# A change to a kernel

A Trainium2 kernel in Tile. Each change is traced through the code before it is run; then its result is given, and at the end why.

## The inputs

From the reference program:

~~~python
kernel_name = 'mk_conv_attn_hybrid_d2_conv_nhwc256_362c03'
~~~

The reference program's inputs, by name, type and shape:

~~~text
x: float32 [1, 64, 64, 256]
L0_conv_W1: float32 [256, 256, 1, 1]
L0_conv_W3: float32 [256, 256, 3, 3]
L0_conv_W5: float32 [256, 256, 5, 5]
L0_conv_Wdw: float32 [768, 1, 3, 3]
L0_conv_Wproj: float32 [256, 256, 1, 1]
L0_conv_temperature: float32 [8, 1, 1]
L1_attn_in_proj_w: float32 [2, 1024, 256]
L1_attn_conv_w: float32 [2, 512, 4]
L1_attn_conv_b: float32 [2, 512]
L1_attn_x_proj_w: float32 [2, 48, 512]
L1_attn_dt_proj_w: float32 [2, 512, 16]
L1_attn_dt_proj_b: float32 [2, 512]
L1_attn_A_log: float32 [2, 512, 16]
L1_attn_Dp: float32 [2, 512]
L1_attn_out_proj_w: float32 [2, 256, 512]
L1_attn_ln_g: float32 [256]
L1_attn_ln_b: float32 [256]
L1_attn_w1: float32 [512, 256]
L1_attn_b1: float32 [512]
L1_attn_w2: float32 [256, 512]
L1_attn_b2: float32 [256]
L1_ffn_Wr: float32 [256, 8]
L1_ffn_br: float32 [8]
L1_ffn_W1: float32 [8, 256, 512]
L1_ffn_b1: float32 [8, 512]
L1_ffn_W2: float32 [8, 512, 256]
L1_ffn_b2: float32 [8, 256]
L1_ffn_gamma: float32 [256]
L1_ffn_beta: float32 [256]
~~~

## The kernel

This version passes the check below. Parts that the changes do not touch are left out, as marked.

~~~python
from contextlib import ExitStack
import concourse.bass as bass
import concourse.tile as tile
from concourse import mybir
from concourse._compat import with_exitstack
from concourse.masks import make_identity
FP = mybir.dt.float32
BF = mybir.dt.bfloat16
I32 = mybir.dt.int32
U32 = mybir.dt.uint32
AF = mybir.ActivationFunctionType
ALU = mybir.AluOpType
AX = mybir.AxisListType
PSUM = bass.MemoryType.PSUM
DRAM = bass.MemoryType.DRAM
P = 128
H = W = 64
NT = H * W
C = 256
CT = C // P
N = 512
NCH = NT // N
NB = NT // P
ROWS = N // W
NE = 8
FF = 512
FT = FF // P
DI = 512
# ... lines 29 to 35 stand in the diff
_FIELDS = [("wdw", 54), ("temp", 2)]
for _d in range(2):
    _FIELDS += [(f"convw{_d}", 16), (f"convb{_d}", 4), (f"dtb{_d}", 4), (f"dp{_d}", 4), (f"alog{_d}", 64)]
_FIELDS += [("lng", 2), ("lnb", 2), ("b1", 4), ("b2", 2), ("wr", 16), ("gamma", 2), ("beta", 2), ("br", 8), ("heads", 8)]
COLS = {}
_at = 0
for _name, _n in _FIELDS:
    COLS[_name] = (_at, _at + _n)
    _at += _n
NCOLS = _at
def step(gen, n=1):
    for _ in range(n):
        if gen is None or next(gen, StopIteration) is StopIteration:
            return False
    return True
def drain(gen):
# ... lines 52 to 59 stand in the diff
        self.gmat = pool.tile([P, P], FP, name="gmat")
        nc.sync.dma_start(out=self.gmat, in_=gmat)
        self.ident = pool.tile([P, P], FP, name="ident")
        make_identity(nc, self.ident)
        self.mean_mat = pool.tile([P, P], FP, name="mean_mat")
# ... lines 65 to 74 stand in the diff
        nc.tensor.matmul(ps, cx.mean_mat, src[:, t, :], start=t == 0, stop=t == CT - 1)
    yield
# ... lines 77 to 83 stand in the diff
    for t in range(CT):
# ... lines 85 to 94 stand in the diff
    RB = 16
    BN = RB * W
    with ExitStack() as ctx:
        one = ctx.enter_context(tc.tile_pool(name="a_one", bufs=1))
        wp = ctx.enter_context(tc.tile_pool(name="a_w", bufs=7))
        padp = ctx.enter_context(tc.tile_pool(name="a_pad", bufs=2))
        accp = ctx.enter_context(tc.tile_pool(name="a_acc", bufs=3))
        sm = ctx.enter_context(tc.tile_pool(name="a_sm", bufs=2))
        pcv = ctx.enter_context(tc.tile_pool(name="a_pcv", bufs=4, space=PSUM))
        pms = ctx.enter_context(tc.tile_pool(name="a_pms", bufs=4, space=PSUM))
        xs = [kS[:, t, :].rearrange("p (h w) -> p h w", w=W) for t in range(CT)]
        for t in range(CT):
            for half in range(2):
                nc.sync.dma_start(
                    out=kS[:, t, 2048 * half : 2048 * half + 2048],
                    in_=xT[P * t : P * t + P, 2048 * half : 2048 * half + 2048],
                )
        def load_w(wk, co, ks):
            tiles = []
            for dy in range(ks):
                w_t = wp.tile([P, CT, ks, P], FP, name="w", tag="w")
                nc.sync.dma_start(out=w_t, in_=wk[co, dy])
                tiles.append(w_t)
            return tiles
# ... lines 119 to 128 left out
        for t in range(CT):
            stats = sm.tile([P, NCH, 6], FP, name="stats", tag="stats")
            for c in range(NCH):
# ... lines 132 to 135 left out
        ps = pms.tile([P, N], FP, name="ps", tag="ps")
        nc.tensor.matmul(ps[:, 0:CT], cx.gmat, mv[:, :, 0], start=True, stop=True)
        nc.vector.tensor_copy(gmean, ps[:, 0:CT])
        dm = one.tile([P, CT], FP, name="dm")
        nc.vector.tensor_tensor(dm, mv[:, :, 0], gmean, ALU.subtract)
        nc.vector.tensor_tensor(dm, dm, dm, ALU.mult)
        nc.vector.tensor_tensor(dm, dm, mv[:, :, 1], ALU.add)
        ps = pms.tile([P, N], FP, name="ps", tag="ps")
        nc.tensor.matmul(ps[:, 0:CT], cx.gmat, dm, start=True, stop=True)
        nc.scalar.activation(grstd, ps[:, 0:CT], AF.Sqrt, bias=cx.eps)
        nc.vector.reciprocal(grstd, grstd)
        for r in range(0, H, 16):
            for t in range(CT):
                nc.vector.tensor_scalar(
                    xpad[:, t, 2 + r : 18 + r, 2 : W + 2], xs[t][:, r : r + 16, :],
                    gmean[:, t : t + 1], grstd[:, t : t + 1], ALU.subtract, ALU.mult,
# ... lines 152 to 159 left out
        def conv_rows(wt, ks, pad, c):
# ... lines 161 to 173 left out
            nc.scalar.copy(pad[:, 1 + ROWS * c : 1 + ROWS * c + ROWS, 1 : W + 1], ps)
        def depthwise(pad, ch, b, acc):
            dst = acc.rearrange("p (h w) -> p h w", w=W)
            for tap in range(9):
                dy, dx = divmod(tap, 3)
                src = pad[:, RB * b + dy : RB * b + dy + RB, dx : dx + W]
                w_ap = cx.col("wdw", 9 * ch + tap)
                if tap == 0:
                    nc.vector.tensor_scalar(dst, src, w_ap, None, ALU.mult)
                else:
                    nc.vector.scalar_tensor_tensor(dst, src, w_ap, dst, ALU.mult, ALU.add)
        def finish_v(acc, t, b):
            for g in range(0, BN // P, 4):
                ps = pms.tile([P, 4, P], FP, name="ps", tag="ps")
                for i in range(4):
                    nc.tensor.transpose(ps[:, i, :], acc[:, P * (g + i) : P * (g + i + 1)], cx.ident)
                kb = b * (BN // P) + g
                nc.scalar.copy(vT[:, kb : kb + 4, P * t : P * t + P], ps)
# ... lines 192 to 195 left out
        def finish_qk(acc, t, b, is_q):
            for j in range(BN // N):
                a = acc[:, N * j : N * j + N]
                sq = sm.tile([P, N], FP, name="sq", tag="sq")
                nc.scalar.activation(sq, a, AF.Square)
                ps = pms.tile([P, N], FP, name="ps", tag="ps")
                nc.tensor.matmul(ps, blk32, sq, start=True, stop=True)
                rn = sm.tile([P, N], FP, name="rn", tag="rn")
                nc.vector.tensor_scalar(rn, ps, 1e-24, None, ALU.max)
                nc.scalar.activation(rn, rn, AF.Sqrt)
                nc.vector.reciprocal(rn, rn)
                if is_q:
                    nc.vector.scalar_tensor_tensor(a, a, temp[:, t : t + 1], rn, ALU.mult, ALU.mult)
                else:
                    nc.vector.tensor_tensor(a, a, rn, ALU.mult)
            nc.sync.dma_start(out=(qd if is_q else kd)[t][:, BN * b : BN * b + BN], in_=acc)
        pending = []
        for kind, wk, ks in (("q", w1, 1), ("k", w3, 3), ("v", w5, 5)):
            for t in range(CT):
# ... lines 215 to 218 left out
                for c in range(NCH):
# ... lines 220 to 223 left out
                    while done < H // RB and (RB * done + RB < ROWS * (c + 1) or c == NCH - 1):
# ... lines 225 to 230 left out
                        if kind == "v":
                            pending.append(lambda acc=acc, t=t, b=b: finish_v(acc, t, b))
                        else:
                            pending.append(lambda acc=acc, t=t, b=b, q=kind == "q": finish_qk(acc, t, b, q))
# ... lines 235 to 237 left out
def attention_phase(cx, xT, wproj, qd, kS, vT, x1d, ud):
    nc, tc = cx.nc, cx.tc
    with ExitStack() as ctx:
        one = ctx.enter_context(tc.tile_pool(name="b_one", bufs=1))
        qp = ctx.enter_context(tc.tile_pool(name="b_q", bufs=2))
        ep = ctx.enter_context(tc.tile_pool(name="b_e", bufs=6))
        sm = ctx.enter_context(tc.tile_pool(name="b_sm", bufs=2))
        op = ctx.enter_context(tc.tile_pool(name="b_o", bufs=2))
        tl = ctx.enter_context(tc.tile_pool(name="b_tl", bufs=1))
# ... lines 247 to 259 left out
        def project(c, oT):
# ... lines 261 to 271 left out
            x1 = tl.tile([P, CT, N], FP, name="x1", tag="x1")
# ... lines 273 to 279 left out
        behind = None
        q_next = load_q(0)
        for c in range(NCH):
# ... lines 283 to 286 left out
            for t in range(CT):
# ... lines 288 to 300 left out
                last = None
                for kb in range(NB):
# ... lines 303 to 316 left out
                    last = (kb, es)
# ... lines 318 to 325 left out
                nc.vector.tensor_tensor(oT[:, t, :], o, rs, ALU.mult)
            drain(behind)
            behind = project(c, oT)
        drain(behind)
def general_attention_phase(cx, xT, wproj, over, qs, qd, kd, vd, md, x1d, ud):
    nc, tc = cx.nc, cx.tc
    with tc.tile_pool(name="g_q", bufs=2) as pool:
        for t in range(CT):
            q_t = pool.tile([P, NT], FP, name="q", tag="q")
            nc.sync.dma_start(out=q_t, in_=qs[t])
            nc.vector.tensor_scalar(q_t, q_t, over[:, t : t + 1], None, ALU.mult)
            nc.sync.dma_start(out=qd[t], in_=q_t)
    with ExitStack() as ctx:
        one = ctx.enter_context(tc.tile_pool(name="g_one", bufs=1))
        kbp = ctx.enter_context(tc.tile_pool(name="g_kb", bufs=1))
        ep = ctx.enter_context(tc.tile_pool(name="g_e", bufs=4))
        sm = ctx.enter_context(tc.tile_pool(name="g_sm", bufs=2))
        tl = ctx.enter_context(tc.tile_pool(name="g_tl", bufs=1))
        psc = ctx.enter_context(tc.tile_pool(name="g_psc", bufs=2, space=PSUM))
        pav = ctx.enter_context(tc.tile_pool(name="g_pav", bufs=2, space=PSUM))
        pmx = ctx.enter_context(tc.tile_pool(name="g_pmx", bufs=1, space=PSUM))
        wpj = one.tile([P, CT, C], FP, name="wpj")
        nc.sync.dma_start(out=wpj, in_=wproj)
        oT = one.tile([P, CT, NT], FP, name="oT")
        vT = one.tile([P, NB, C], FP, name="vT")
# ... lines 351 to 363 left out
        def rows(p, h):
            r = 64 * (p % 2) + 32 * h
            return slice(r, r + 32)
        def load_pair(p):
            i = p % 2
            for h in range(2):
                nc.sync.dma_start(out=kz[i][64 * h : 64 * h + 32, :], in_=kd[p // 2][rows(p, h), :])
# ... lines 371 to 373 left out
        def maxima(p):
# ... lines 375 to 378 left out
            def load_q(c):
                for h in range(2):
                    nc.gpsimd.dma_start(
                        out=qb[c % 3][64 * h : 64 * h + 32, h, :], in_=qd[p // 2][rows(p, h), N * c : N * c + N]
                    )
            load_q(0)
            for b in range(NB):
                if b % 4 == 0 and b // 4 + 1 < NCH:
                    load_q(b // 4 + 1)
                part = sm.tile([P, 2, NCH], FP, name="part", tag="part")
                for kc in range(NCH):
# ... lines 390 to 396 left out
                    if kc == NCH - 1:
                        nc.vector.tensor_reduce(nmx[:, :, b : b + 1], part, AX.X, ALU.max, negate=True)
                    yield
            ps = pmx.tile([P, 2, N], FP, name="mx", tag="mx")
            nc.tensor.transpose(ps[0:64, 0, 0:P], nmx.rearrange("p h b -> p (h b)"), cx.ident)
# ... lines 402 to 404 left out
            yield
        def project(c):
            xr = tl.tile([P, CT, N], FP, name="xr", tag="xr")
            nc.sync.dma_start(out=xr, in_=xT[:, N * c : N * c + N].rearrange("(t p) n -> p t n", p=P))
            yield
            ps = pmx.tile([P, 2, N], FP, name="mx", tag="mx")
            for co in range(CT):
                for t in range(CT):
                    nc.tensor.matmul(
                        ps[:, co, :], wpj[:, t, P * co : P * co + P], oT[:, t, N * c : N * c + N],
                        start=t == 0, stop=t == CT - 1,
                    )
            yield
            x1 = tl.tile([P, CT, N], FP, name="x1", tag="x1")
            nc.vector.tensor_tensor(x1, xr, ps, ALU.add)
            nc.sync.dma_start(out=x1d[c], in_=x1)
            yield
            u = tl.tile([P, CT, N], FP, name="u", tag="u")
            yield from layer_norm(cx, tl, lambda: pmx.tile([P, 2, N], FP, name="mx", tag="mx")[:, 0, :], x1, u)
            nc.sync.dma_start(out=ud[c], in_=u)
            yield
        def load_qx(p, c):
            q_t = qx[c % 3]
            for h in range(2):
                nc.sync.dma_start(
                    out=q_t[64 * h : 64 * h + 32, h, :], in_=qd[p // 2][rows(p, h), N * c : N * c + N]
# ... lines 431 to 435 left out
        drain(maxima(0))
        behind = None
        for p in range(4):
            if p < 3:
                behind = maxima(p + 1)
            kz_p, va_p = kz[p % 2], va[p % 2]
            load_qx(p, 0)
            for c in range(NCH):
                if c + 1 < NCH:
# ... lines 445 to 453 left out
                last = None
                for kb in range(NB):
# ... lines 456 to 459 left out
                        )
                    e = ep.tile([P, 2, N], FP, name="e", tag="e")
                    nc.scalar.activation(e, ps, AF.Exp)
                    if last is not None:
                        weigh(*last)
                    last = (kb, e)
                    step(behind)
                weigh(*last)
                rs = sm.tile([P, N], FP, name="rs", tag="rs")
                for h in range(2):
                    nc.vector.reciprocal(rs[64 * h : 64 * h + 32, :], av[64 * h + 32 : 64 * h + 64, :])
                    nc.vector.tensor_tensor(
                        oT[rows(p, h), p // 2, N * c : N * c + N],
                        av[64 * h : 64 * h + 32, :], rs[64 * h : 64 * h + 32, :], ALU.mult,
                    )
                if p == 3:
# ... lines 476 to 499 stand in the diff
                lst.append(t_)
            a = one.tile([P, ET * DS], FP, name=f"aneg{d}")
            nc.scalar.activation(a, cx.col(f"alog{d}", 0, ET * DS), AF.Exp)
            nc.vector.tensor_scalar(a, a, -1.0, None, ALU.mult)
            aneg.append(a)
# ... lines 505 to 701 stand in the diff
        one = ctx.enter_context(tc.tile_pool(name="d_one", bufs=1))
        io = ctx.enter_context(tc.tile_pool(name="d_io", bufs=3))
        hp = ctx.enter_context(tc.tile_pool(name="d_h", bufs=2))
        tl = ctx.enter_context(tc.tile_pool(name="d_tl", bufs=2))
        pmm = ctx.enter_context(tc.tile_pool(name="d_pmm", bufs=4, space=PSUM))
        po = ctx.enter_context(tc.tile_pool(name="d_po", bufs=2, space=PSUM))
        pln = ctx.enter_context(tc.tile_pool(name="d_pln", bufs=2, space=PSUM))
        mean = one.tile([P, CT], FP, name="mean")
        nc.vector.tensor_reduce(mean, usum, AX.X, ALU.add)
        mrep = one.tile([P, CT, P], FP, name="mrep")
        nc.vector.tensor_scalar(mrep, mean[:, :, None].to_broadcast([P, CT, P]), 1.0 / NT, None, ALU.mult)
        ps = pln.tile([P, N], FP, name="ln", tag="ln")
        for t in range(CT):
            nc.tensor.matmul(
                ps[:, 0:NE], mrep[:, t, :], cx.col("wr", NE * t, NE), start=t == 0, stop=t == CT - 1
            )
        logits = one.tile([P, NE], FP, name="logits")
        nc.vector.tensor_tensor(logits, ps[:, 0:NE], cx.col("br", 0, NE), ALU.add)
        def softmax(x, nm):
            nmax = one.tile([P, 1], FP, name=f"nmax{nm}")
            nc.vector.tensor_reduce(nmax, x, AX.X, ALU.max, negate=True)
            ex = one.tile([P, NE], FP, name=f"ex{nm}")
            nc.scalar.activation(ex, x, AF.Exp, bias=nmax)
            tot = one.tile([P, 1], FP, name=f"tot{nm}")
            nc.vector.tensor_reduce(tot, ex, AX.X, ALU.add)
            nc.vector.reciprocal(tot, tot)
            nc.vector.tensor_scalar(ex, ex, tot, None, ALU.mult)
            return ex
        rw = softmax(logits, 0)
        load = one.tile([P, NE], FP, name="load")
        nc.vector.tensor_scalar(load, rw, float(NT), None, ALU.mult)
# ... lines 733 to 736 left out
        nc.vector.reciprocal(cut, cut)
        nc.vector.tensor_scalar(cut, cut, CAPACITY, None, ALU.mult)
        nc.vector.tensor_tensor(cut, cut, rw, ALU.mult)
# ... lines 740 to 747 left out
        nc.vector.tensor_tensor(den, top[:, 1:2], top[:, 0:1], ALU.subtract)
        nc.scalar.activation(tw[:, 1:2], den, AF.Exp)
        nc.vector.tensor_scalar(den, tw[:, 1:2], 1.0, None, ALU.add)
        nc.vector.reciprocal(den, den)
        nc.vector.tensor_scalar(tw, tw, den, None, ALU.mult)
# ... lines 753 to 758 left out
        nc.vector.tensor_scalar(rowf, rowf, float(P), lanef, ALU.mult, ALU.add)
        w1s, w2s, b1s = [], [], []
        b2s = one.tile([P, CT], FP, name="b2s")
        for k in range(2):
            row = one.tile([P, 1], U32, name=f"row{k}")
            nc.vector.tensor_copy(row, rowf[:, k : k + 1])
            ew = one.tile([P, EXPERT_ROW], FP, name=f"ew{k}")
            nc.gpsimd.indirect_dma_start(
                out=ew, out_offset=None, in_=experts, in_offset=bass.IndirectOffsetOnAxis(ap=row, axis=0)
            )
            a, b, c = 2 * FF, 2 * FF + 4 * C, 2 * FF + 4 * C + FT
            w2k = one.tile([P, FT, C], FP, name=f"w2k{k}")
            nc.vector.tensor_scalar(
                w2k, ew[:, a:b].rearrange("p (f d) -> p f d", f=FT), tw[:, k : k + 1], None, ALU.mult
            )
            if k == 0:
                nc.vector.tensor_scalar(b2s, ew[:, c:], tw[:, 0:1], None, ALU.mult)
            else:
                nc.vector.scalar_tensor_tensor(b2s, ew[:, c:], tw[:, 1:2], b2s, ALU.mult, ALU.add)
            w1s.append(ew[:, 0:a].rearrange("p (t f) -> p t f", t=CT))
            w2s.append(w2k)
            b1s.append(ew[:, b:c])
        def load(c):
            u = io.tile([P, CT, N], FP, name="u", tag="u")
            nc.sync.dma_start(out=u, in_=u2d[c])
            x = io.tile([P, CT, N], FP, name="x", tag="x")
            nc.sync.dma_start(out=x, in_=x2d[c])
            return u, x
        def finish(c, r, x):
            o = io.tile([P, CT, N], FP, name="o", tag="o")
            yield from layer_norm(cx, tl, lambda: pln.tile([P, N], FP, name="ln", tag="ln"), r, o)
            for t in range(CT):
                nc.vector.tensor_scalar(
                    o[:, t, :], o[:, t, :], cx.col("gamma", t), cx.col("beta", t), ALU.mult, ALU.add
                )
            nc.vector.tensor_tensor(o, o, x, ALU.add)
            nc.sync.dma_start(out=outT[:, N * c : N * c + N].rearrange("(t p) n -> p t n", p=P), in_=o)
            yield
        behind = None
        for c in range(NCH):
            u, x = load(c)
            h = hp.tile([P, 2, FT, N], FP, name="h", tag="h")
            for k in range(2):
                for f in range(FT):
                    ps = pmm.tile([P, N], FP, name="mm", tag="mm")
# ... lines 804 to 807 left out
                    nc.scalar.activation(h[:, k, f, :], ps, AF.Gelu, bias=b1s[k][:, f : f + 1])
                    step(behind)
            r = tl.tile([P, CT, N], FP, name="r", tag="r")
            for co in range(CT):
                ps = po.tile([P, N], FP, name="o", tag="o")
                for k in range(2):
                    for f in range(FT):
                        nc.tensor.matmul(
                            ps, w2s[k][:, f, P * co : P * co + P], h[:, k, f, :],
                            start=k + f == 0, stop=k == 1 and f == FT - 1,
                        )
                nc.vector.scalar_tensor_tensor(
                    r[:, co, :], ps, b2s[:, co : co + 1], u[:, co, :], ALU.add, ALU.add
                )
            drain(behind)
            behind = finish(c, r, x)
        drain(behind)
@with_exitstack
def kernel_body(
    ctx: ExitStack, tc: tile.TileContext, xT, small, gmat, w1, w3, w5, wproj,
    w_in, w_x, w_dt, w_out, w_m1, w_m2, experts, outT,
):
# ... lines 830 to 836 stand in the diff
    qd = scratch(CT, [P, NT], "qd")
    kd = scratch(CT, [P, NT], "kd")
    qg = scratch(CT, [P, NT], "qg")
# ... lines 840 to 852 stand in the diff
    over = const.tile([P, CT], FP, name="over")
    nc.vector.tensor_scalar(over, cx.col("temp", 0, CT), -1.0, None, ALU.mult)
    nc.vector.tensor_tensor(over, over, cx.col("temp", 0, CT), ALU.max)
    nc.vector.tensor_scalar(over, over, 1.0 / SAFE, 1.0, ALU.mult, ALU.max)
    hot = const.tile([P, NE], FP, name="hot")
    nc.vector.tensor_scalar(hot, cx.col("heads", 0, NE), -1.0, None, ALU.mult)
    nc.vector.tensor_tensor(hot, hot, cx.col("heads", 0, NE), ALU.max)
    hottest = const.tile([P, 1], FP, name="hottest")
    nc.vector.tensor_reduce(hottest, hot, AX.X, ALU.max)
    beyond = const.tile([P, 1], I32, name="beyond")
    nc.vector.tensor_scalar(beyond, hottest, SAFE, None, ALU.is_gt)
    with tc.tile_pool(name="kv", bufs=1) as kv:
        kS = kv.tile([P, CT, NT], FP, name="kS")
# ... lines 866 to 882 stand in the diff
        k = w.shape[-1]
        return w.reshape(CT, P, CT, P, k, k).transpose(0, 4, 3, 2, 5, 1)
    a = "L1_attn_"
    f = "L1_ffn_"
    fields = {
        "wdw": chan(i["L0_conv_Wdw"].reshape(3 * C, 9)),
        "temp": chan(np.repeat(i["L0_conv_temperature"].reshape(-1), 32)),
        "lng": chan(i[a + "ln_g"]), "lnb": chan(i[a + "ln_b"]), "b1": chan(i[a + "b1"]), "b2": chan(i[a + "b2"]),
        "wr": chan(i[f + "Wr"]), "gamma": chan(i[f + "gamma"]), "beta": chan(i[f + "beta"]),
        "br": np.repeat(i[f + "br"][None, :], P, axis=0),
        "heads": np.repeat(i["L0_conv_temperature"].reshape(1, -1), P, axis=0),
    }
    for d in range(2):
# ... lines 896 to 902 stand in the diff
        [
            i[f + "W1"].reshape(NE, CT, P, FF).transpose(0, 2, 1, 3).reshape(NE * P, CT * FF),
            i[f + "W2"].reshape(NE, FT, P, C).transpose(0, 2, 1, 3).reshape(NE * P, FT * C),
            i[f + "b1"].reshape(NE, FT, P).transpose(0, 2, 1).reshape(NE * P, FT),
            i[f + "b2"].reshape(NE, CT, P).transpose(0, 2, 1).reshape(NE * P, CT),
        ],
        axis=1,
    )
    return {
        "xT": i["x"].reshape(NT, C).T,
        "small": small,
        "gmat": np.kron(np.eye(P // 8), np.ones((8, 8)) / 8).astype(np.float32),
# ... lines 915 to 921 stand in the diff
        "experts": experts,
    }
def kernel(**inputs):
    import numpy as np
    import concourse.bacc as bacc
    from concourse.bass_utils import run_bass_kernel_spmd
    nc = bacc.Bacc("TRN2", target_bir_lowering=False, num_devices=1)
    arrays, args = {}, {}
    for name, value in _layout(inputs).items():
        value = np.ascontiguousarray(value)
        arrays[f"in_{name}"] = value
        args[name] = nc.dram_tensor(f"in_{name}", value.shape, mybir.dt.from_np(value.dtype), kind="ExternalInput").ap()
    args["outT"] = nc.dram_tensor("outT", (C, NT), FP, kind="ExternalOutput").ap()
    with tile.TileContext(nc) as tc:
        kernel_body(tc, **args)
    r = run_bass_kernel_spmd(nc, [arrays], core_ids=[0])
    return np.ascontiguousarray(r.results[0]["outT"].T).reshape(1, H, W, C)
~~~

## The check

Each version is built for the chip and then run in the instruction-level simulator with its race detector on. The run must end, and the outputs must be finite and agree with the reference within bounds. A version can fail by a data race, a semaphore race, a deadlock, NaN or inf, wrong values, a read of memory that it has not written, or a refusal by the build. The simulator fills memory that was never written with NaN and refuses most reads of bytes that still belong to an earlier tile. Tile gives a tile its slot at its first write; tiles of one tag take their slots in the order in which the code first writes them, while other ready work may be reordered; a deadlock over slots is found when the kernel is built.

## Change 1, to the kernel above

~~~diff
--- before.py
+++ after.py
@@ -29,7 +29,7 @@
 ET = DI // P
 DS = 16
 DR = 16
-SG = 2
+SQ = DS // 4
 CAPACITY = 640.0
 SAFE = 40.0
 EXPERT_ROW = 2 * FF + 4 * C + FT + CT
@@ -52,8 +52,9 @@
     while step(gen):
         pass
 class Ctx:
-    def __init__(self, tc, pool, small, gmat):
+    def __init__(self, tc, pool, rows, small, gmat):
         nc = self.nc = tc.nc
+        self.rows = rows
         self.tc = tc
         self.small = pool.tile([P, NCOLS], FP, name="small")
         nc.sync.dma_start(out=self.small, in_=small)
@@ -65,10 +66,14 @@
         nc.vector.memset(self.mean_mat, 1.0 / C)
         self.eps = pool.tile([P, 1], FP, name="eps")
         nc.vector.memset(self.eps, 1e-5)
+        self.sel = pool.tile([P, 32], FP, name="sel")
+        nc.vector.tensor_copy(self.sel, self.ident[:, 0:32])
+        for s in range(1, 4):
+            nc.vector.tensor_tensor(self.sel, self.sel, self.ident[:, 32 * s : 32 * s + 32], ALU.add)
     def col(self, name, i=0, n=1):
         a = COLS[name][0] + i
         return self.small[:, a : a + n]
-def layer_norm(cx, pool, new_psum, src, dst):
+def layer_norm(cx, pool, new_psum, src, dst, mul=None):
     nc = cx.nc
     ps = new_psum()
     for t in range(CT):
@@ -77,7 +82,7 @@
     xc = pool.tile([P, CT, N], FP, name="ln_xc", tag="ln_xc", bufs=1)
     nc.vector.tensor_tensor(xc, src, ps[:, None, :].to_broadcast([P, CT, N]), ALU.subtract)
     yield
-    sq = pool.tile([P, CT, N], FP, name="ln_sq", tag="ln_sq", bufs=1)
+    sq = dst
     nc.scalar.activation(sq, xc, AF.Square)
     yield
     ps = new_psum()
@@ -85,10 +90,20 @@
         nc.tensor.matmul(ps, cx.mean_mat, sq[:, t, :], start=t == 0, stop=t == CT - 1)
     yield
     rstd = pool.tile([P, N], FP, name="ln_rstd", tag="ln_rstd", bufs=1)
-    nc.scalar.activation(rstd, ps, AF.Sqrt, bias=cx.eps)
+    nc.scalar.activation(rstd[0:1, :], ps[0:1, :], AF.Sqrt, bias=cx.eps[0:1, :])
+    row = cx.rows.tile([1, N], FP, name="ln_row", tag="ln_row", bufs=2)
+    nc.sync.dma_start(out=row, in_=rstd[0:1, :])
     yield
-    nc.vector.reciprocal(rstd, rstd)
-    nc.vector.tensor_tensor(dst, xc, rstd[:, None, :].to_broadcast([P, CT, N]), ALU.mult)
+    few = pool.tile([P, N // P], FP, name="ln_few", tag="ln_few", bufs=1)
+    nc.sync.dma_start(out=few, in_=row.rearrange("o (p j) -> (o p) j", p=P))
+    yield
+    nc.vector.reciprocal(few, few)
+    inv = cx.rows.tile([1, N], FP, name="ln_inv", tag="ln_inv", bufs=2)
+    nc.sync.dma_start(out=inv.rearrange("o (p j) -> (o p) j", p=P), in_=few)
+    yield
+    nc.sync.dma_start(out=rstd, in_=inv.to_broadcast([P, N]))
+    yield
+    (mul or nc.vector).tensor_tensor(dst, xc, rstd[:, None, :].to_broadcast([P, CT, N]), ALU.mult)
     yield
 def conv_phase(cx, xT, w1, w3, w5, temp, qd, kd, vd, kS, vT):
     nc, tc = cx.nc, cx.tc
@@ -476,24 +491,25 @@
                     drain(behind)
                     behind = project(c)
             drain(behind)
-def mamba_phase(cx, w_in, w_x, w_dt, w_out, w1, w2, x1d, ud, bcd, x2d, u2d, usum):
+def mamba_phase(cx, w_in, w_x, w_dt, w_out, w1, w2, x1d, ud, bcd, dtd, x2d, u2d, usum):
     nc, tc = cx.nc, cx.tc
     with ExitStack() as ctx:
         one = ctx.enter_context(tc.tile_pool(name="c_one", bufs=1))
         pr = ctx.enter_context(tc.tile_pool(name="c_pr", bufs=2))
-        sp = ctx.enter_context(tc.tile_pool(name="c_sp", bufs=1))
+        sp = ctx.enter_context(tc.tile_pool(name="c_sp", bufs=2))
         bcp = ctx.enter_context(tc.tile_pool(name="c_bc", bufs=2))
-        dap = ctx.enter_context(tc.tile_pool(name="c_da", bufs=3))
-        hp = ctx.enter_context(tc.tile_pool(name="c_h", bufs=2))
+        dtp = ctx.enter_context(tc.tile_pool(name="c_dt", bufs=3))
+        up = ctx.enter_context(tc.tile_pool(name="c_u", bufs=3))
+        hp = ctx.enter_context(tc.tile_pool(name="c_h", bufs=3))
         tl = ctx.enter_context(tc.tile_pool(name="c_tl", bufs=1))
-        py = ctx.enter_context(tc.tile_pool(name="c_py", bufs=1, space=PSUM))
+        pda = ctx.enter_context(tc.tile_pool(name="c_pda", bufs=2, space=PSUM))
+        py = ctx.enter_context(tc.tile_pool(name="c_py", bufs=2, space=PSUM))
         pmm = ctx.enter_context(tc.tile_pool(name="c_pmm", bufs=2, space=PSUM))
-        ptl = ctx.enter_context(tc.tile_pool(name="c_ptl", bufs=2, space=PSUM))
-        win, wx, wdt, wout, aneg, halo, state = [], [], [], [], [], [], []
+        win, wx, wout, aneg, halo, state, taps = [], [], [], [], [], [], []
         for d in range(2):
             for lst, src, shape, nm in (
                 (win, w_in, [P, CT, 2 * DI], "win"), (wx, w_x, [P, ET, DR + 2 * DS], "wx"),
-                (wdt, w_dt, [DR, DI], "wdt"), (wout, w_out, [P, ET, C], "wout"),
+                (wout, w_out, [P, ET, C], "wout"),
             ):
                 t_ = one.tile(shape, FP, name=f"{nm}{d}")
                 nc.sync.dma_start(out=t_, in_=src[d])
@@ -505,197 +521,232 @@
             hl = one.tile([P, ET, 3], FP, name=f"halo{d}")
             nc.vector.memset(hl, 0.0)
             halo.append(hl)
-            st = one.tile([P, ET, DS], FP, name=f"state{d}")
+            st = one.tile([P, DI // 32, SQ], FP, name=f"state{d}")
             nc.vector.memset(st, 0.0)
             state.append(st)
+            tp = one.tile([P, ET * 4, P], FP, name=f"taps{d}")
+            for j in range(ET * 4):
+                nc.vector.tensor_scalar(tp[:, j, :], cx.ident, cx.col(f"convw{d}", j), None, ALU.mult)
+            taps.append(tp)
+        wdt = one.tile([32 + DR, DI], FP, name="wdt")
+        for d in range(2):
+            nc.sync.dma_start(out=wdt[32 * d : 32 * d + DR, :], in_=w_dt[d])
         w1s = one.tile([P, CT, 2 * C], FP, name="w1s")
         nc.sync.dma_start(out=w1s, in_=w1)
         w2s = one.tile([P, FT, C], FP, name="w2s")
         nc.sync.dma_start(out=w2s, in_=w2)
+        b1c = one.tile([P, FT], FP, name="b1c")
+        nc.vector.tensor_scalar(b1c, cx.col("b1", 0, FT), 0.01, None, ALU.mult)
         def mm_psum():
             return pmm.tile([P, N], FP, name="mm", tag="mm")
-        def tail_psum():
-            return ptl.tile([P, N], FP, name="tl", tag="tl")
-        def prepare(i, got):
+        def in_proj(d, u, e):
+            ps = mm_psum()
+            for t in range(CT):
+                nc.tensor.matmul(
+                    ps, win[d][:, t, P * e : P * e + P], u[:, t, ::-1] if d else u[:, t, :],
+                    start=t == 0, stop=t == CT - 1,
+                )
+            return ps
+        def gate(i):
+            yield
+            z = sp.tile([P, ET, N], FP, name="z", tag="z", bufs=1)
+            gots[i]["z"] = z
+            for e in range(ET):
+                nc.scalar.activation(z[:, e, :], in_proj(i % 2, gots[i]["u"], ET + e), AF.Silu)
+                yield
+        def prepare(i):
             c, d = divmod(i, 2)
             u = pr.tile([P, CT, N], FP, name="u", tag="u")
             nc.sync.dma_start(out=u, in_=ud[NCH - 1 - c if d else c])
             yield
-            def in_proj(e):
+            xp = sp.tile([P, ET, N + 3], FP, name="xp", tag="wide", bufs=1)
+            nc.scalar.copy(xp[:, :, 0:3], halo[d])
+            for e in range(ET):
+                nc.scalar.copy(xp[:, e, 3:], in_proj(d, u, e))
+                yield
+            nc.scalar.copy(halo[d], xp[:, :, N : N + 3])
+            xc = pr.tile([P, ET, N], FP, name="xc", tag="xc")
+            gots[i] = {"u": u, "xc": xc}
+            for e in range(ET):
                 ps = mm_psum()
-                for t in range(CT):
+                for k in range(4):
                     nc.tensor.matmul(
-                        ps, win[d][:, t, P * e : P * e + P], u[:, t, ::-1] if d else u[:, t, :],
-                        start=t == 0, stop=t == CT - 1,
+                        ps, taps[d][:, 4 * e + k, :], xp[:, e, k : k + N], start=k == 0, stop=k == 3
                     )
-                return ps
-            xp = sp.tile([P, ET, N + 3], FP, name="xp", tag="xp")
-            nc.vector.tensor_copy(xp[:, :, 0:3], halo[d])
-            for e in range(ET):
-                nc.scalar.copy(xp[:, e, 3:], in_proj(e))
+                nc.scalar.activation(xc[:, e, :], ps, AF.Silu, bias=cx.col(f"convb{d}", e))
                 yield
-            nc.vector.tensor_copy(halo[d], xp[:, :, N : N + 3])
-            xc = pr.tile([P, ET, N], FP, name="xc", tag="xc")
-            for e in range(ET):
-                a = xc[:, e, :]
-                nc.vector.tensor_scalar(
-                    a, xp[:, e, 0:N], cx.col(f"convw{d}", 4 * e), cx.col(f"convb{d}", e), ALU.mult, ALU.add
-                )
-                for k in range(1, 4):
-                    nc.vector.scalar_tensor_tensor(
-                        a, xp[:, e, k : k + N], cx.col(f"convw{d}", 4 * e + k), a, ALU.mult, ALU.add
-                    )
-                yield
-            z = pr.tile([P, ET, N], FP, name="z", tag="z")
-            for e in range(ET):
-                nc.scalar.copy(z[:, e, :], in_proj(ET + e))
-                yield
-            nc.scalar.activation(xc, xc, AF.Silu)
-            nc.scalar.activation(z, z, AF.Silu)
-            yield
             ps = mm_psum()
             nx = DR + 2 * DS
             for e in range(ET):
                 nc.tensor.matmul(ps[0:nx, :], wx[d][:, e, :], xc[:, e, :], start=e == 0, stop=e == ET - 1)
-            xd = pr.tile([nx, N], FP, name="xd", tag="xd")
-            nc.vector.tensor_copy(xd, ps[0:nx, :])
-            nc.sync.dma_start(out=bcd[i], in_=xd[DR:nx, :])
-            yield
-            dt = pr.tile([P, ET, N], FP, name="dt", tag="dt")
+            xd = sp.tile([nx, N], FP, name="xd", tag="xd", bufs=1)
+            nc.scalar.copy(xd, ps[0:nx, :])
+            at = 0 if d else DR
+            nc.sync.dma_start(out=bcd[i], in_=xd[at : at + 2 * DS, :])
+            yield
+            ex = sp.tile([P, ET, N + 3], FP, name="ex", tag="wide", bufs=1)
+            dt = sp.tile([P, ET, N], FP, name="dt", tag="dt", bufs=1)
+            r = slice(32 * d, 32 * d + DR)
             for e in range(ET):
                 ps = mm_psum()
-                nc.tensor.matmul(ps, wdt[d][:, P * e : P * e + P], xd[0:DR, :], start=True, stop=True)
-                bias = cx.col(f"dtb{d}", e)
-                ex = sp.tile([P, N], FP, name="ex", tag="ex", bufs=2)
-                nc.scalar.activation(ex, ps, AF.Abs, bias=bias)
-                nc.vector.tensor_scalar(dt[:, e, :], ps, bias, 0.0, ALU.add, ALU.max)
-                nc.scalar.activation(ex, ex, AF.Exp, scale=-1.0)
-                lg = sp.tile([P, N], FP, name="lg", tag="lg", bufs=2)
-                nc.scalar.activation(lg, ex, AF.Ln, bias=1.0)
-                rd = sp.tile([P, N], FP, name="rd", tag="rd", bufs=2)
-                nc.vector.tensor_scalar(rd, ex, 1.0, -1.0, ALU.add, ALU.add)
-                nc.vector.tensor_tensor(rd, ex, rd, ALU.subtract)
-                nc.vector.tensor_tensor(lg, lg, rd, ALU.add)
-                nc.vector.tensor_tensor(dt[:, e, :], dt[:, e, :], lg, ALU.add)
+                nc.tensor.matmul(ps, wdt[r, P * e : P * e + P], xd[r, :], start=True, stop=True)
+                nc.scalar.activation(ex[:, e, 0:N], ps, AF.Abs, bias=cx.col(f"dtb{d}", e))
+                nc.scalar.activation(dt[:, e, :], ps, AF.Relu, bias=cx.col(f"dtb{d}", e))
                 yield
-            dtx = pr.tile([P, ET, N], FP, name="dtx", tag="dtx")
-            nc.vector.tensor_tensor(dtx, dt, xc, ALU.mult)
-            got.update(xc=xc, z=z, dt=dt, dtx=dtx)
-            yield
-        def scan(i, got, behind):
+            nc.scalar.activation(ex[:, :, 0:N], ex[:, :, 0:N], AF.Exp, scale=-1.0)
+            yield
+            for e in range(ET):
+                lg = sp.tile([P, N], FP, name="lg", tag="lg")
+                nc.scalar.activation(lg, ex[:, e, 0:N], AF.Ln, bias=1.0)
+                rd = sp.tile([P, N], FP, name="rd", tag="rd", bufs=1)
+                nc.gpsimd.tensor_scalar(rd, ex[:, e, 0:N], 1.0, -1.0, ALU.add, ALU.add)
+                nc.gpsimd.tensor_tensor(rd, ex[:, e, 0:N], rd, ALU.subtract)
+                nc.gpsimd.tensor_tensor(rd, rd, lg, ALU.add)
+                nc.gpsimd.tensor_tensor(dt[:, e, :], dt[:, e, :], rd, ALU.add)
+                nc.sync.dma_start(out=dtd[2 * i][P * e : P * e + P, :], in_=dt[:, e, :])
+                dtx = sp.tile([P, N], FP, name="dtx", tag="dtx", bufs=1)
+                nc.gpsimd.tensor_tensor(dtx, dt[:, e, :], xc[:, e, :], ALU.mult)
+                nc.sync.dma_start(out=dtd[2 * i + 1][P * e : P * e + P, :], in_=dtx)
+                yield
+        def load_bc(i):
+            tiles = []
+            for nm, r in (("b", 0), ("c", DS)):
+                t_ = bcp.tile([P, SQ, N], FP, name=nm, tag=nm)
+                rows = bcd[i][r : r + DS, :].rearrange("(k s) n -> s k n", s=4)
+                for s in range(4):
+                    nc.sync.dma_start(
+                        out=t_[32 * s : 32 * s + 32], in_=rows[s : s + 1].to_broadcast([32, SQ, N])
+                    )
+                tiles.append(t_)
+            return tiles
+        def load_dt(i, e, j):
+            tiles = []
+            for v, nm in enumerate(("dtr", "dtxr")):
+                t_ = dtp.tile([P, 2, N], FP, name=nm, tag=nm)
+                r = P * e + 32 * j
+                rows = dtd[2 * i + v][r : r + 64, :].rearrange("(j p) n -> p j n", p=32)
+                for s in range(4):
+                    nc.sync.dma_start(out=t_[32 * s : 32 * s + 32], in_=rows)
+                tiles.append(t_)
+            return tiles
+        def finish(i, e, k, hs, y):
+            for j in range(4):
+                nc.tensor.matmul(
+                    y[32 * j : 32 * j + 32, :], cx.sel, hs[j // 2][:, j % 2, :], start=k == 0, stop=k == SQ - 1
+                )
+            if k < SQ - 1:
+                return
             c, d = divmod(i, 2)
-            dt, dtx = got["dt"], got["dtx"]
-            y = py.tile([P, ET, N], FP, name="y", tag="y")
-            def load_bc(s0):
-                tiles = []
-                for nm, r in (("b", 0), ("c", DS)):
-                    t_ = bcp.tile([P, SG, N], FP, name=nm, tag=nm)
-                    nc.sync.dma_start(
-                        out=t_, in_=bcd[i][r + s0 : r + s0 + SG, :][None, :, :].to_broadcast([P, SG, N])
-                    )
-                    tiles.append(t_)
-                return tiles
-            def emit(e, s0, da):
-                for s in range(SG):
-                    nc.tensor.matmul(
-                        y[:, e, :], cx.ident, da[:, s, :], start=s0 + s == 0, stop=s0 + s == DS - 1
-                    )
-            nxt = load_bc(0)
-            last = None
-            for s0 in range(0, DS, SG):
-                bt, ct = nxt
-                if s0 + SG < DS:
-                    nxt = load_bc(s0 + SG)
-                for e in range(ET):
-                    da = dap.tile([P, SG, N], FP, name="da", tag="da")
-                    for s in range(SG):
-                        k = DS * e + s0 + s
-                        nc.scalar.activation(da[:, s, :], dt[:, e, :], AF.Exp, scale=aneg[d][:, k : k + 1])
-                    h = hp.tile([P, SG, N], FP, name="h", tag="h")
-                    nc.vector.tensor_tensor(h, bt, dtx[:, e, None, :].to_broadcast([P, SG, N]), ALU.mult)
-                    for s in range(SG):
-                        nc.vector.tensor_tensor_scan(
-                            h[:, s, :], da[:, s, :], h[:, s, :], state[d][:, e, s0 + s : s0 + s + 1],
-                            ALU.mult, ALU.add,
-                        )
-                    nc.gpsimd.tensor_copy(state[d][:, e, s0 : s0 + SG], h[:, :, N - 1])
-                    nc.vector.tensor_tensor(da, h, ct, ALU.mult)
-                    if last is not None:
-                        emit(*last)
-                    last = (e, s0, da)
-                    step(behind)
-            emit(*last)
-            g, z = got["xc"], got["z"]
-            for e in range(ET):
-                nc.vector.scalar_tensor_tensor(
-                    g[:, e, :], g[:, e, :], cx.col(f"dp{d}", e), y[:, e, :], ALU.mult, ALU.add
-                )
-            nc.vector.tensor_tensor(g, g, z, ALU.mult)
+            g, z = gots[i]["xc"], gots[i]["z"]
+            nc.vector.scalar_tensor_tensor(g[:, e, :], g[:, e, :], cx.col(f"dp{d}", e), y, ALU.mult, ALU.add)
+            nc.gpsimd.tensor_tensor(g[:, e, :], g[:, e, :], z[:, e, :], ALU.mult)
+            if e < ET - 1:
+                return
+            if d == 0:
+                m_of[c] = tl.tile([P, CT, N], FP, name="m", tag="m")
             for co in range(CT):
                 ps = mm_psum()
-                for e in range(ET):
+                for f in range(ET):
                     nc.tensor.matmul(
-                        ps, wout[d][:, e, P * co : P * co + P], g[:, e, :], start=e == 0, stop=e == ET - 1
+                        ps, wout[d][:, f, P * co : P * co + P], g[:, f, :], start=f == 0, stop=f == ET - 1
                     )
                 if d == 0:
-                    nc.vector.tensor_copy(m_of[c][:, co, :], ps)
+                    nc.scalar.copy(m_of[c][:, co, :], ps)
                 else:
                     nc.vector.tensor_tensor(m_of[c][:, co, :], m_of[c][:, co, :], ps, ALU.add)
+            if d == 1:
+                tails.append(tail(c))
         def tail(c):
             m = m_of[c]
-            x1 = tl.tile([P, CT, N], FP, name="x1", tag="x1")
+            hn = tl.tile([P, CT, N], FP, name="hn", tag="hn")
+            yield from layer_norm(cx, tl, mm_psum, m, hn, nc.gpsimd)
+            for t in range(CT):
+                nc.scalar.activation(
+                    hn[:, t, :], hn[:, t, :], AF.Identity, scale=cx.col("lng", t), bias=cx.col("lnb", t)
+                )
+            x1 = tl.tile([P, CT, N], FP, name="x1", tag="ln_xc")
             nc.sync.dma_start(out=x1, in_=x1d[c])
-            hn = tl.tile([P, CT, N], FP, name="hn", tag="hn")
-            yield from layer_norm(cx, tl, tail_psum, m, hn)
-            for t in range(CT):
-                nc.vector.tensor_scalar(
-                    hn[:, t, :], hn[:, t, :], cx.col("lng", t), cx.col("lnb", t), ALU.mult, ALU.add
-                )
-            yield
-            nc.vector.tensor_tensor(x1, x1, m, ALU.add)
-            a1 = tl.tile([P, FT, N], FP, name="a1", tag="a1")
+            yield
+            nc.gpsimd.tensor_tensor(m, x1, m, ALU.add)
+            a1 = sp.tile([P, FT, N + 3], FP, name="a1", tag="wide", bufs=1)
             for f in range(FT):
-                ps = tail_psum()
+                ps = mm_psum()
                 for t in range(CT):
                     nc.tensor.matmul(ps, w1s[:, t, P * f : P * f + P], hn[:, t, :], start=t == 0, stop=t == CT - 1)
-                nc.scalar.activation(a1[:, f, :], ps, AF.Identity, bias=cx.col("b1", f))
-                nc.vector.scalar_tensor_tensor(a1[:, f, :], a1[:, f, :], 0.01, a1[:, f, :], ALU.mult, ALU.max)
+                a = a1[:, f, 0:N]
+                nc.scalar.activation(a, ps, AF.Identity, scale=0.01, bias=b1c[:, f : f + 1])
+                nc.vector.scalar_tensor_tensor(a, ps, cx.col("b1", f), a, ALU.add, ALU.max)
                 yield
-            x2 = x1
+            x2 = m
             for co in range(CT):
-                ps = tail_psum()
+                ps = mm_psum()
                 for f in range(FT):
-                    nc.tensor.matmul(ps, w2s[:, f, P * co : P * co + P], a1[:, f, :], start=f == 0, stop=f == FT - 1)
+                    nc.tensor.matmul(ps, w2s[:, f, P * co : P * co + P], a1[:, f, 0:N], start=f == 0, stop=f == FT - 1)
                 nc.vector.scalar_tensor_tensor(
-                    x2[:, co, :], ps, cx.col("b2", co), x1[:, co, :], ALU.add, ALU.add
+                    x2[:, co, :], ps, cx.col("b2", co), m[:, co, :], ALU.add, ALU.add
                 )
                 yield
             nc.sync.dma_start(out=x2d[c], in_=x2)
             u2 = tl.tile([P, CT, N], FP, name="u2", tag="hn")
-            yield from layer_norm(cx, tl, tail_psum, x2, u2)
+            yield from layer_norm(cx, tl, mm_psum, x2, u2, nc.gpsimd)
             nc.sync.dma_start(out=u2d[c], in_=u2)
             nc.vector.tensor_reduce(usum[:, :, c : c + 1], u2, AX.X, ALU.add)
             yield
-        def both(a, b):
-            alive = True
-            while alive:
-                alive = step(a) | step(b)
-                yield
-        m_of = {}
-        got = {}
-        drain(prepare(0, got))
-        rest = None
+        def background(i):
+            yield from gate(i)
+            if i + 1 < 2 * NCH:
+                yield from prepare(i + 1)
+            ready.add(i + 1)
+            while tails:
+                yield from tails.pop()
+        m_of, tails, ready = {}, [], set()
+        gots = {}
+        drain(prepare(0))
+        bc_next = load_bc(0)
+        dts = {(0, 0, j): load_dt(0, 0, j) for j in (0, 2)}
+        last = None
         for i in range(2 * NCH):
-            c, d = divmod(i, 2)
-            if d == 0:
-                m_of[c] = tl.tile([P, CT, N], FP, name="m", tag="m", bufs=2)
-            nxt = {}
-            behind = both(prepare(i + 1, nxt) if i + 1 < 2 * NCH else None, rest)
-            scan(i, got, behind)
+            d = i % 2
+            behind = background(i)
+            bt, ct = bc_next
+            for e in range(ET):
+                if e == ET - 1 and i + 1 < 2 * NCH:
+                    while i + 1 not in ready:
+                        step(behind)
+                    bc_next = load_bc(i + 1)
+                nxt = (i, e + 1) if e < ET - 1 else (i + 1, 0)
+                if nxt[0] < 2 * NCH:
+                    dts[nxt + (0,)] = load_dt(*nxt, 0)
+                y = py.tile([P, N], FP, name="y", tag="y")
+                for k in range(SQ):
+                    hs = []
+                    for j in range(0, 4, 2):
+                        dtr, dtxr = dts[i, e, j]
+                        g = 4 * e + j
+                        da = pda.tile([P, 2, N], FP, name="da", tag="da")
+                        for v in range(2):
+                            a = SQ * (g + v) + k
+                            nc.scalar.activation(da[:, v, :], dtr[:, v, :], AF.Exp, scale=aneg[d][:, a : a + 1])
+                        u = up.tile([P, 2, N], FP, name="dbx", tag="dbx")
+                        nc.gpsimd.tensor_tensor(u, dtxr, bt[:, k, None, :].to_broadcast([P, 2, N]), ALU.mult)
+                        for v in range(2):
+                            nc.vector.tensor_tensor_scan(
+                                da[:, v, :], da[:, v, :], u[:, v, :], state[d][:, g + v, k : k + 1],
+                                ALU.mult, ALU.add,
+                            )
+                        nc.vector.tensor_copy(state[d][:, g : g + 2, k], da[:, :, N - 1])
+                        h = hp.tile([P, 2, N], FP, name="h", tag="h")
+                        nc.vector.tensor_tensor(h, da, ct[:, k, None, :].to_broadcast([P, 2, N]), ALU.mult)
+                        hs.append(h)
+                        step(behind, 1 if d else 2)
+                        if j == 0 and last is not None:
+                            finish(*last)
+                        if k == SQ - 1 and j == 0 and nxt[0] < 2 * NCH:
+                            dts[nxt + (2,)] = load_dt(*nxt, 2)
+                    last = (i, e, k, hs, y)
             drain(behind)
-            rest = tail(c) if d else None
-            got = nxt
-        drain(rest)
+        finish(*last)
+        drain(tails.pop())
 def expert_phase(cx, experts, x2d, u2d, usum, outT):
     nc, tc = cx.nc, cx.tc
     with ExitStack() as ctx:
@@ -830,7 +881,7 @@
     const = ctx.enter_context(tc.tile_pool(name="const", bufs=1))
     dram = ctx.enter_context(tc.tile_pool(name="dram", bufs=1, space=DRAM))
     nc = tc.nc
-    cx = Ctx(tc, const, small, gmat)
+    cx = Ctx(tc, const, dram, small, gmat)
     usum = const.tile([P, CT, NCH], FP, name="usum")
     def scratch(n, shape, nm):
         return [dram.tile(shape, FP, name=f"{nm}{i}") for i in range(n)]
@@ -840,13 +891,14 @@
     md = scratch(4, [64, P], "md")
     x1d = scratch(NCH, [P, CT, N], "x1d")
     ud = scratch(NCH, [P, CT, N], "ud")
-    bcd = scratch(2 * NCH, [2 * DS, N], "bcd")
+    bcd, dtd = scratch(2 * NCH, [2 * DS, N], "bcd"), scratch(4 * NCH, [DI, N], "dtd")
     x2d = scratch(NCH, [P, CT, N], "x2d")
     u2d = scratch(NCH, [P, CT, N], "u2d")
     vd = dram.tile([P, NB, C], FP, name="vd")
-    x1g, ug, x2g, u2g, bcg = (
+    x1g, ug, x2g, u2g, bcg, dtg = (
         scratch(NCH, [P, CT, N], "x1g"), scratch(NCH, [P, CT, N], "ug"), scratch(NCH, [P, CT, N], "x2g"),
         scratch(NCH, [P, CT, N], "u2g"), scratch(2 * NCH, [2 * DS, N], "bcg"),
+        scratch(4 * NCH, [DI, N], "dtg"),
     )
     temp = const.tile([P, CT], FP, name="temp")
     nc.vector.tensor_scalar(temp, cx.col("temp", 0, CT), SAFE, -SAFE, ALU.min, ALU.max)
@@ -866,17 +918,19 @@
         vT = kv.tile([P, NB, C], FP, name="vT")
         conv_phase(cx, xT, w1, w3, w5, temp, qd, kd, vd, kS, vT)
         attention_phase(cx, xT, wproj, qd, kS, vT, x1d, ud)
-    mamba_phase(cx, w_in, w_x, w_dt, w_out, w_m1, w_m2, x1d, ud, bcd, x2d, u2d, usum)
+    mamba_phase(cx, w_in, w_x, w_dt, w_out, w_m1, w_m2, x1d, ud, bcd, dtd, x2d, u2d, usum)
     expert_phase(cx, experts, x2d, u2d, usum, outT)
     with tc.If(nc.values_load(beyond[0:1, 0:1]) > 0):
         general_attention_phase(cx, xT, wproj, over, qd, qg, kd, vd, md, x1g, ug)
-        mamba_phase(cx, w_in, w_x, w_dt, w_out, w_m1, w_m2, x1g, ug, bcg, x2g, u2g, usum)
+        mamba_phase(cx, w_in, w_x, w_dt, w_out, w_m1, w_m2, x1g, ug, bcg, dtg, x2g, u2g, usum)
         expert_phase(cx, experts, x2g, u2g, usum, outT)
 def _layout(i):
     import numpy as np
     def chan(a):
         a = a.reshape(-1, P, *a.shape[1:])
         return np.moveaxis(a, 0, 1).reshape(P, -1)
+    def quads(a):
+        return a.reshape(DI // 32, 32, SQ, 4).transpose(3, 1, 0, 2).reshape(P, -1)
     def lhs(w):
         return np.moveaxis(w.T.reshape(-1, P, w.shape[0]), 0, 1)
     def conv_w(w):
@@ -896,7 +950,7 @@
         fields |= {
             f"convw{d}": chan(i[a + "conv_w"][d]), f"convb{d}": chan(i[a + "conv_b"][d]),
             f"dtb{d}": chan(i[a + "dt_proj_b"][d]), f"dp{d}": chan(i[a + "Dp"][d]),
-            f"alog{d}": chan(i[a + "A_log"][d]),
+            f"alog{d}": quads(i[a + "A_log"][d]),
         }
     small = np.concatenate([fields[n] for n, _ in _FIELDS], axis=1)
     experts = np.concatenate(
@@ -915,7 +969,7 @@
         "w1": conv_w(i["L0_conv_W1"]), "w3": conv_w(i["L0_conv_W3"]), "w5": conv_w(i["L0_conv_W5"]),
         "wproj": lhs(i["L0_conv_Wproj"].reshape(C, C)),
         "w_in": np.stack([lhs(w) for w in i[a + "in_proj_w"]]),
-        "w_x": np.stack([lhs(w) for w in i[a + "x_proj_w"]]),
+        "w_x": np.stack([lhs(w) for w in (i[a + "x_proj_w"][0], np.roll(i[a + "x_proj_w"][1], -DR, axis=0))]),
         "w_dt": i[a + "dt_proj_w"].transpose(0, 2, 1),
         "w_out": np.stack([lhs(w) for w in i[a + "out_proj_w"]]),
         "w_m1": lhs(i[a + "w1"]), "w_m2": lhs(i[a + "w2"]),
~~~

### Trace

1. Hunks in order.
- `SG` gives way to `SQ` = 4.
- `Ctx` gains `rows` (the DRAM pool) and `sel` [128, 32].
- `layer_norm`: `sq = dst`. The reciprocal goes through DRAM tags `ln_row` and `ln_inv` (bufs 2) and `ln_few` [128, 4]. The last multiply may run on GpSimd.
- Mamba pools: PSUM `pda` 2, `py` 2, `pmm` 2; SBUF `dtp`, `up`, `hp` at 3. New `taps`, `b1c`, one `wdt` [48, 512], `state` [128, 16, 4].
- `gate`, `prepare`: convolution by matmul, tag `wide` (bufs 1) for `xp`, `ex`, `a1`; `dt` and `dtx` go to DRAM `dtd`.
- `load_bc`, `load_dt`, `finish`, `tail`, `background`, and a scan in place in PSUM.
- Scratch `dtd`, `dtg`; host `quads`; rolled `w_x[1]`.

2. PSUM. `da` [128, 2, 512] fp32 is 2 banks × 2, `y` 1 × 2, `mm` 1 × 2. That makes 8 of 8 banks.

3. SBUF in the mamba phase, bytes per partition, tiles rounded up to 32.
- `one`: win 16384, wx 1536, wout 8192, aneg 512, halo 128, state 512, taps 16384, wdt 2048, w1s and w2s 8192, b1c 32 = 53920.
- `pr`: 8192 + 16384 = 24576.
- `sp`: z 8192, wide 8256, xd 2048, dt 8192, lg 4096, rd 2048, dtx 2048 = 34880.
- `bcp` 32768, `dtp` 24576, `up` 12288, `hp` 12288.
- `tl`: m, hn, ln_xc 12288, rstd 2048, few 32 = 14368.
- `const`: small 286 × 4 → 1152, three matrices 1536, sel 128, usum 64, six small tiles 192 = 3072.

The total is 212736. The Trainium skill, "SBUF — State Buffer", gives about 208 KiB usable, 212992 bytes. It fits by a narrow margin. The same sum for the old version gives 212544, so the growth is 192 bytes.

4. Operands. The GpSimd instructions touch `rd`, `ex`, `lg`, `dt`, `dtx`, `xc`, `dtxr`, `bt`, `u`, `z`, `m`, `x1`, `rstd` and the layer-norm tiles, all in SBUF. The scan reads `da` (PSUM) and `u` (SBUF), and `h = da * ct` reads PSUM and SBUF. The `finish` and `a1` vector instructions each take one PSUM tensor, which meets the one-PSUM-input rule. Writes to `da` are fp32. ScalarE and VectorE meet on `da` inside one tile, where Tile serialises same-bank accesses.

5. Do the `finish` matmuls spoil each other's sums? Outputs start at partitions 0, 32, 64 and 96 of one bank, and the Trainium skill, "TensorE: Matmul & The Clock Gate", lists all four as tile positions. Each has `start=k == 0`. The Trainium skill, "PSUM — Partial Sum Buffer", says the first matmul clears bits only on the quadrants it writes, and that groups in different quadrants are independent. All four use K = 128, so they share one row tile. Each quadrant sums k = 0..3 undisturbed.

6. Layout. Partition 32s + q holds state 4k + s of channel 32G + q, with G = 4e + j + v.
- `quads` gives [s, q, G, k], so column 4G + k, matching `a = SQ * (g + v) + k`. The last trip, e = 3, j = 2, v = 1, k = 3, gives 63 < 64.
- `"(k s) n -> s k n"` picks row 4k + s.
- `load_dt(i, 3, 2)` reads rows 448:512 of 512.
- `sel[p, q]` is 1 where p mod 32 = q, so the matmul sums over s. `hs[j // 2][:, j % 2]` is group 4e + j and lands at partitions 32j.
- d = 1: the roll by −16 orders the rows B, C, dt, so `at = 0` and `r = 32:48`. `wdt[32:48]` is written by the d = 1 DMA, and rows 16:32 are never read.
- `a1` is max(x + b1, 0.01x + 0.01 b1), as before.

The indices agree throughout.

7. Reads before writes. `gate` has 5 yields and `prepare` 1 + 4 + 4 + 1 + 4 + 1 + 4 = 19, so `ready.add` runs on step 25. For d = 1, e = 0..2 give 24 steps and the `while` loop supplies the 25th. Only then are `load_bc(i + 1)` and `load_dt(i + 1, 0, 0)` traced, after all `dtd` writes. `z[:, e]` is complete by step 5, and its first read, `finish(i, 0, 3)`, follows step 9 (d = 1) or 18 (d = 0). `ex` and `a1` are used on 0:N only. `gots[i]` is set in `prepare(i)` before `gate(i)` runs.

8. Slots.
- `dtr`, 3 slots: (0,0,0), (0,0,2), (0,1,0). The fourth, (0,1,2), is traced at k = 3, j = 0, after the last read of (0,0,0).
- `h`, 3 slots: h0, h1, then h2 at the next j = 0, then `finish(*last)` reads h0 and h1 before h3.
- `y`: y(e) is finished at the first j of e + 1, so two slots suffice.
- `xc(i)` ends at the first j of i + 1, and `xc(i + 2)` comes at step 11 of that trip.
- `m(c)` is first written in trip 2c + 1, and `tail(c − 1)` was drained by `drain(behind)` in trip 2c. `tail(7)` is appended by the final `finish` and popped at once.
- `wide` and `ln_xc` users follow one another inside one generator.

9. `z`, one slot. For even i ≥ 2, `step(behind, 2)` traces the first write of z(i) before `finish(i − 1, 3, 3)` reads z(i − 1). Is there a cycle? The Silu waits for the slot while its `in_proj` result holds one `mm` slot. The last reader, `nc.gpsimd.tensor_tensor(g[:, e, :], g[:, e, :], z[:, e, :], ...)`, needs the `y` matmuls, both `h` tiles and one vector instruction. None of these needs `mm`, `z` or a ScalarE instruction traced after the Silu. The old slot frees, the Silu runs and its `mm` slot returns. No cycle forms, and the `finish` closure reads the old tile through `gots[i]["z"]` under its own index.

10. `layer_norm`. `src` is last read when `xc` is formed, so the square may sit in `dst`. The final multiply overwrites `dst` after the variance matmuls, a dependency on the same tile. Every row of `ps` is equal because `mean_mat` is constant, so row 0 suffices. The chain `rstd[0:1]` → `row` → `few` → `inv` → `rstd` uses the same rearrangement both ways, and the broadcast fills all 128 partitions before the multiply. Each hop is a tracked tile access. The call in `attention_phase.project` is among the lines left out. `ln_row` and `ln_inv` are also allocated from the outer pool inside `tc.If`; the Trainium skill does not say how such DRAM tags cross the block, and each earlier tile's last reader precedes the block.

11. Weighing. No fault follows from the printed lines. The open risks are build-time ones: the narrow SBUF margin first, then the DRAM tags inside `tc.If`, then the output at partition 96. The riskiest new access is the early write of z(i), closed by the GpSimd multiply in `finish`, which depends on nothing behind it. The forecast is a pass, with a refusal by the build as the likeliest alternative.

Verdict before the run: it passes the check (chance of passing: 64 in 100).

### Result

The version passed the check. It also gave the right result on a Trainium2 chip.

## Why change 1 passed

A near version deadlocked:

~~~text
DeadlockException: Deadlock detected!
Tile a1_13707 (needed by I-13711, InstActivation from kernel.py::675) is waiting for a slot of tag 'wide' of pool 'c_sp' (bufs=1); all of that tag's slots are held by xp_13578.
Tile mm_13746 (needed by I-13747, InstMatmult from kernel.py::571) is waiting for a slot of tag 'mm' (without tag= or offset=, a tile's tag is its name) of pool 'c_pmm' (bufs=2); all of that tag's slots are held by mm_13708, mm_13728.
Tile u_14906 (needed by I-14907, InstDMACopy from kernel.py::558) is waiting for a slot of tag 'u' (without tag= or offset=, a tile's tag is its name) of pool 'c_pr' (bufs=2); all of that tag's slots are held by u_13562, u_14264.
[cut]
~~~

From that version to this one (the hunks that bear on the fault; 3 others are left out):

~~~diff
--- before.py
+++ after.py
@@ -690,9 +693,12 @@
             nc.vector.tensor_reduce(usum[:, :, c : c + 1], u2, AX.X, ALU.add)
             yield
-        def both(a, b):
-            for gen in (a, b):
-                while step(gen):
-                    yield
-        m_of, tails = {}, []
+        def background(i):
+            yield from gate(i)
+            if i + 1 < 2 * NCH:
+                yield from prepare(i + 1)
+            ready.add(i + 1)
+            while tails:
+                yield from tails.pop()
+        m_of, tails, ready = {}, [], set()
         gots = {}
         drain(prepare(0))
@@ -702,9 +708,10 @@
         for i in range(2 * NCH):
             d = i % 2
-            prep = both(gate(i), prepare(i + 1) if i + 1 < 2 * NCH else None)
+            behind = background(i)
             bt, ct = bc_next
             for e in range(ET):
                 if e == ET - 1 and i + 1 < 2 * NCH:
-                    drain(prep)
+                    while i + 1 not in ready:
+                        step(behind)
                     bc_next = load_bc(i + 1)
                 nxt = (i, e + 1) if e < ET - 1 else (i + 1, 0)
@@ -732,7 +739,5 @@
                         nc.vector.tensor_tensor(h, da, ct[:, k, None, :].to_broadcast([P, 2, N]), ALU.mult)
                         hs.append(h)
-                        step(prep)
-                        if tails:
-                            step(tails[0])
+                        step(behind, 1 if d else 2)
                         if j == 0 and last is not None:
                             finish(*last)
@@ -740,4 +745,5 @@
                             dts[nxt + (2,)] = load_dt(*nxt, 2)
                     last = (i, e, k, hs, y)
+            drain(behind)
         finish(*last)
         drain(tails.pop())
~~~

The weak place is tag `wide` (bufs=1), shared by `xp`, `ex` and `a1`, whose users all draw on the two `mm` slots. The rule comes from the message and the check's statement of slot order: a one-slot tag passes on only after its holder's last read, and `mm` tiles are written in code order.

The near version ran `step(prep)` and `step(tails[0])` at every `j`. On even trips `xp` is written from step 7 and read by the `taps` matmuls at steps 11 to 14, while `tail` reaches `a1` at step 12. So a1_13707 waits for `wide`, held by xp_13578. mm_13708 and mm_13728, likely the first two `a1` products, cannot be emptied without `a1`. mm_13746 gets no slot; the matmul that needs it stands at line 571, thirteen lines below the `u` load at line 558, which in the printed `prepare` is the `taps` matmul, a reader of `xp`. The wait of u_14906 likely follows from this cycle. The build found it, so no program existed.

Here `background(i)` reaches `while tails: yield from tails.pop()` only after `yield from prepare(i + 1)`, so every read of `xp` and `ex` is traced before `a1`. The `drain(behind)` at the end of the trip finishes `tail` before the next `xp`. No reader of the tile that holds `wide` before `a1` therefore waits for an `mm` slot behind the tiles that feed `a1`.

The trace in hindsight. Step 8 decided it with "`wide` and `ln_xc` users follow one another inside one generator", given in one line without the `mm` cycle it prevents; step 11 ranked `z` as the riskiest access. The sums 212736 and 212544 and the counts 5, 19 and 25 recount. Step 3 rested on an assumed 32-byte rounding; step 10 on the left-out call in `attention_phase.project` and a guess about DRAM tags across `tc.If`. The build settles the SBUF margin, the DRAM tags in `tc.If` and the output at partition 96. No run shows whether the `tc.If` body executed.

To carry over. When tiles of two generators share a bufs=1 tag and a small PSUM tag, count the yields to see whether the second tile's first write is traced before the first tile's last read. If it is, check whether its pending PSUM tiles can fill every slot that the remaining readers need.
